# A change to a kernel

A Trainium2 kernel in raw Bass. Each change is traced through the code before it is run; then its result is given, and at the end why.

## The inputs

From the reference program:

~~~python
kernel_name = 'mk_macaron_d1_jaxref_r8_c6a4de'
~~~

The reference program's inputs, by name, type and shape:

~~~text
L0_attn_x: float32 [8, 1024, 128]
L0_attn_Wq: float32 [128, 128]
L0_attn_Wk: float32 [128, 128]
L0_attn_Wv: float32 [128, 128]
L0_attn_Wo: float32 [128, 128]
L0_attn_bo: float32 [128]
L0_ffn_Wg: float32 [8, 128, 512]
L0_ffn_Wu: float32 [8, 128, 512]
L0_ffn_Wd: float32 [8, 512, 128]
~~~

## The kernel

This version passes the check below. Parts that the changes do not touch are left out, as marked.

~~~python
from collections import defaultdict
from contextlib import ExitStack
import concourse.bass as bass
from concourse import mybir
P = 128
F32 = mybir.dt.float32
F16 = mybir.dt.float16
BF16 = mybir.dt.bfloat16
I32 = mybir.dt.int32
ALU = mybir.AluOpType
ACT = mybir.ActivationFunctionType
AX = mybir.AxisListType
LN_EPS = 1e-5
ATT_EPS = 1e-5
HEADS = 16
W_EXP = 4
MIN_EXP = 40
H_EXP = 2 * (7 + W_EXP + 1) - 15
EXP_MASK = 0x7F800000
# ... lines 20 to 26 left out
def macaron_program(nc, x_d, wq_d, wk_d, wv_d, wo_d, bo_d, wg_d, wu_d, wd_d, out_d):
    B, L, E = x_d.shape
    X, _, FF = wg_d.shape
    D = E // HEADS
    T = 512
    TT = T // P
    BB = L // T
    NB = B * BB
# ... lines 35 to 52 stand in the diff
    seg_of = {fb: s for s, fb in enumerate(segs)}
    NS = len(segs)
    NU = NS * NC
    parts = [(s, CUTS[z], CUTS[z + 1]) for z in range(NZ) for s in range(2)] + [(s, 0, NC) for s in range(2, NS)]
    units = [(s, c) for s, c0, c1 in parts for c in range(c0, c1)]
    starts, ends_at, u = [], [], 0
    for s, c0, c1 in parts:
# ... lines 60 to 64 left out
    NF, N_ALL = seg_end[0], seg_end[1]
    assert B == 8 and len(seg_of) == 2 * NB
    pe_at, act_at, dve_at, pool_at, sp_at = (defaultdict(list) for _ in range(5))
    load, pair, held = defaultdict(int), {}, {}
# ... lines 69 to 78 left out
    def vector(t, kind, i, n, two=False):
# ... lines 80 to 97 left out
    def take(t, kind, i, then=None):
# ... lines 99 to 106 left out
    def layer_norm(t, i, of):
# ... lines 108 to 113 left out
        act_at[t + TT].append((of + "hi", i))
        t = gpsimd(t + TT + 1, of + "lo", i, 1)
        sp_at[t].append((of + "T", i))
        normed[of] = t
        return t + 1
    evacs = []
    def results(t, e):
# ... lines 121 to 127 stand in the diff
        return units.index((0, SL * x))
    for x in range(X):
        for w, lead in (("g", -6), ("u", -5), ("d", 0)):
            t = LATE.get((w, x), max(first_use(x) + lead, 0))
            if x or w == "d":
                act_at[t].append(("w" + w + "_hi", x))
                if (w, x) in VECTOR_LOW:
# ... lines 135 to 138 left out
    for t, kind, i in MAXIMA:
        dve_at[t].append((kind, i))
        load[t] += SPARE
    for t, i in SPREADS:
        held[t - 1] = held[t] = ("spread", i)
        pe_at[t].append(("spread", i))
    def blocks_of(b):
# ... lines 146 to 155 stand in the diff
            for e in range(2, 2 * NZ - 1):
                results(ends_at[e] + LAG + 1, e)
        elif s > 1:
            layer_norm(NC * s - NORM_LEAD, s, "")
        if 0 < s < NS - 1:
            t = results(seg_end[s] + LAG + 1, s + 2 * NZ - 2)
# ... lines 162 to 209 left out
        for half in range(2):
# ... lines 211 to 213 left out
        for half in range(2):
# ... lines 215 to 265 left out
    owed.update({5: 1, 6: 1, 21: 1})
    down_in, made = defaultdict(list), 0
    for t in range(LAG, LAST):
        while made < min(NU, t - LAG + 1 - owed[t]) and not (t == made + LAG and made in starts):
            down_in[t].append(made)
            made += 1
    assert made == NU
# ... lines 273 to 279 stand in the diff
    with ExitStack() as ctx:
        def sb(name, shape, dt=F32):
            return ctx.enter_context(nc.sbuf_tensor(name, shape, dt))
        wg_hi, wg_lo = sb("wg_hi", [P, NC * P], F16), sb("wg_lo", [P, NC * P], F16)
        wu_hi, wu_lo = sb("wu_hi", [P, NC * P], F16), sb("wu_lo", [P, NC * P], F16)
        wd_hi, wd_lo = sb("wd_hi", [P, NC * P], F16), sb("wd_lo", [P, NC * P], F16)
        x_tok = sb("x_tok", [P, NB * TT, E])
        n_raw = NC * P
# ... lines 288 to 291 left out
        raw_g, raw_u, raw_d = (arena[:, i * n_raw:(i + 1) * n_raw] for i in range(3))
# ... lines 293 to 312 left out
        xn_hi, xn_lo, xa_hi, xa_lo = xn[:, :, 0, :], xn[:, :, 1, :], xa[:, :, 0, :], xa[:, :, 1, :]
        xn_tok = sb("xn_tok", [P, 2, T])
        half_tok = sb("half_tok", [P, 4, 2, T], F16)
        stats = sb("stats", [P, 4, TT, 6])
        mean_var = sb("mean_var", [P, 4, TT, 2])
        var_eps, rstd = sb("var_eps", [P, 4, TT]), sb("rstd", [P, 4, TT])
        shift = sb("shift", [P, 4, TT])
        minus_half = sb("minus_half", [P, TT])
        ident, ones = sb("ident", [P, P]), sb("ones", [P, P])
        ident_half = sb("ident_half", [P, P], BF16)
        watt_raw = [sb(f"w{w}_raw", [P, P]) for w in "qkvo"]
        watt_half, watt_turned = sb("watt_half", [P, 8, P], F16), sb("watt_turned", [P, 8, P], F16)
# ... lines 325 to 347 stand in the diff
        rep_d = nc.dram_tensor("rep_scratch", (B, 2, P, L), F32, kind="Internal").ap()
        term_d = nc.dram_tensor("term_scratch", (B, D, P, P), F32, kind="Internal").ap()
        turn_d = nc.dram_tensor("turn_scratch", (NE + NB, T, E), F32, kind="Internal").ap()
        rden_d = nc.dram_tensor("rden_scratch", (B, HEADS, L), F32, kind="Internal").ap()
        sems = {}
        def sem(name):
            if name not in sems:
                sems[name] = ctx.enter_context(nc.semaphore(name))
            return sems[name]
# ... lines 357 to 362 left out
        def x_flat(blk):
            return x_block(blk).rearrange("p t e -> p (t e)")
        def cols(j, n=T):
            return slice(j * n, (j + 1) * n)
        def by_vector(w, x):
            return x == 0 and w != "d" or (w, x) in VECTOR_LOW
        def low_of(w, x):
# ... lines 370 to 378 stand in the diff
        @block.sync
        def _(sp):
            def load_x(blk):
                sp.dma_start(x_block(blk), block_rows(x_rows, blk)).then_inc(sem(f"x_in{blk}"), 16)
            def turn_out(kind, i, to):
                sp.wait_ge(sem("turn"), evac[kind, i])
                for k in range(P // Q32):
                    sp.dma_start(turn_d[to, :, cols(k, Q32)].rearrange("(s p) n -> p s n", p=Q32),
                                 turn_sb[cols(k, Q32), :].rearrange("p (s n) -> p s n", n=Q32)
# ... lines 388 to 394 stand in the diff
                else:
# ... lines 396 to 406 stand in the diff
                sp.dma_start(watt_raw[i][:, :], src).then_inc(sem(f"watt_in{i}"), 16)
            sp.dma_start(bo_col, bo_d.rearrange("(e a) -> e a", a=1)).then_inc(sem("bo_in"), 16)
            for blk in range(2, NB):
                load_x(blk)
            for n in range(FIRST, LAST):
                for kind, i in sp_at[n]:
                    if kind == "T":
                        sp.wait_ge(sem("lo"), i - 1)
# ... lines 415 to 432 left out
                    elif kind == "k_rep":
# ... lines 434 to 438 left out
                        sp.dma_start(ring("k_rep", i), src.to_broadcast([HEADS, D, L])).then_inc(sem(f"k_rep{i % NR}"), 16)
                    elif kind == "q_rep":
# ... lines 441 to 445 left out
                        sp.dma_start(ring("q_rep", i), src.to_broadcast([HEADS, D, L])).then_inc(sem(f"q_rep{i % NR}"), 16)
# ... lines 447 to 460 left out
                    elif kind == "rden_load":
                        sp.wait_ge(sem("rden_store"), 16 * (i + 1))
                        src = rden_d[i, :, :].rearrange("h (a t) -> h a t", a=1)
                        sp.dma_start(rden, src.to_broadcast([HEADS, D, L])).then_inc(sem("rden_load"), 16)
# ... lines 465 to 472 left out
                    elif kind == "out":
                        blk = segs[parts[i][0]][1]
                        if i < NE - 1:
                            sp.wait_ge(sem("resid"), 16 * (i + 1))
                            sp.dma_start(block_rows(out_rows, blk), x_block(blk)).then_inc(sem("out"), 16)
                        else:
                            for half in range(2):
                                sp.wait_ge(sem("resid_last"), half + 1)
                                sp.dma_start(block_rows(out_rows, blk)[:, cols(half, TT // 2), :],
                                             x_block(blk)[:, cols(half, TT // 2), :]).then_inc(sem("out"), 16)
            sp.wait_ge(sem("out"), 16 * (NB + 1))
        @block.tensor
        def _(pe):
            def take_turn(kind, i):
                before = turn[kind, i] - 1
                if before >= 0:
                    was, k = turns[before]
# ... lines 490 to 512 stand in the diff
                pe.wait_ge(sem("xn_hi"), 1)
                for w, high, banks in (("g", wg_hi, gate_ps), ("u", wu_hi, up_ps)):
                    for n in range(NG):
                        if n == 0:
                            pe.wait_ge(sem(f"w{w}_first"), 1)
# ... lines 518 to 525 stand in the diff
                        pe.matmul(banks[n][:, :], high[:, cols(n, P)], xn_lo[:, 0, :], start=False, stop=False)
            def gate_high(n):
                s, c = units[n]
                i, bank = s % NX, gate_ps[n % NG]
                if c == 0:
                    pe.wait_ge(sem("lo_first"), 2) if s == 1 else pe.wait_ge(sem(f"xn_T{i}"), 16 * (s // NX))
                if s == 0 and c % SL == 0:
                    pe.wait_ge(sem("wg_hi"), c // SL + 1)
# ... lines 534 to 537 left out
            def gate_low(n):
                s, c = units[n]
                if s == 0 and c % SL == 0:
                    pe.wait_ge(low_of("g", c // SL), low_count("g", c // SL))
                pe.matmul(gate_ps[n % NG][:, :], wg_lo[:, cols(c, P)], xn_hi[:, s % NX, :], start=False, stop=True
                          ).then_inc(sem("gate"), 1)
            def up(n):
                s, c = units[n]
                i, bank = s % NX, up_ps[n % NUP]
                if s == 0 and c % SL == 0 and n:
                    pe.wait_ge(sem("wu_hi"), c // SL + 1)
                if n >= NF + NUP:
                    pe.wait_ge(sem("h_lo"), n - NUP - NF + 1)
# ... lines 551 to 555 left out
                if s == 0 and c % SL == 0:
                    pe.wait_ge(low_of("u", c // SL), low_count("u", c // SL))
                pe.matmul(bank[:, :], wu_lo[:, cols(c, P)], xn_hi[:, i, :], start=False, stop=True).then_inc(sem("up"), 1)
            def down(n):
                s, c = units[n]
                i = n % NH
                pe.wait_ge(sem("h_lo"), n - NF + 1) if n >= NF else pe.wait_ge(sem("h_lo_first"), n + 1)
                if s == 0 and c % SL == 0:
                    pe.wait_ge(sem("wd_hi"), c // SL + 1)
                if n == 0:
                    pe.wait_ge(sem("lo_first"), 2)
# ... lines 567 to 571 left out
                if s == 0 and c % SL == 0:
                    pe.wait_ge(low_of("d", c // SL), low_count("d", c // SL))
# ... lines 574 to 582 left out
            pe.wait_ge(sem("pool_half"), 1)
            idle(WARM[0])
            pe.wait_ge(sem("pool_const"), 1)
            spread(0)
            idle(WARM[1])
            norm_T(0)
            idle(WARM[2])
# ... lines 590 to 595 stand in the diff
                    gate_low(n)
                if 0 <= n < NU:
                    up(n)
                for kind, i in pe_at[n]:
                    if kind == "spread":
                        spread(i)
                for i in down_in[n]:
                    down(i)
                for kind, i in pe_at[n]:
                    if kind == "out_T":
                        take_turn(kind, i)
                        for t in range(TT):
                            if t % 2 == 0:
                                pe.wait_ge(sem("down_evac"), i + 1 + t // 2)
                            made = pe.transpose((misc_ps, gate_ps[0])[t // 2][:, cols(t, P)], down_sb[:, cols(t, P)], ident[:, :])
                            if t % 2:
                                made.then_inc(sem("out_T"), 1)
# ... lines 613 to 625 left out
                    elif kind == "wo":
                        pe.wait_ge(sem("out_lo"), i // BB + 1)
                        take_turn(kind, i)
                        j = cols(i % BB)
                        pe.matmul(misc_ps[:, :], watt_hi[3], out_hi[:, j], start=True, stop=False)
                        pe.matmul(misc_ps[:, :], watt_hi[3], out_lo[:, j], start=False, stop=False)
                        pe.matmul(misc_ps[:, :], watt_lo[3], out_hi[:, j], start=False, stop=True
                                  ).then_inc(sem("wo"), 1)
                    elif kind == "watt_spread":
# ... lines 635 to 650 stand in the diff
                    act.activation(raw[:, cols(x, FF)], raw[:, cols(x, FF)], ACT.Copy, scale=scale[of[z]]
                                   ).then_inc(sem(f"w{w}_scaled"), 1)
            def silu(n):
                act.wait_ge(sem("gate"), n + 1)
                if n >= 3:
                    act.wait_ge(sem("h"), n - 2)
                act.activation(silu_sb[:, n % 3, :], gate_ps[n % NG][:, :], ACT.Silu, scale=unscale[G[group(n)]]
                               ).then_inc(sem("silu"), 1)
            def high(n):
# ... lines 660 to 662 left out
                act.activation(h_hi[:, n % NH, :], up_ps[n % NUP][:, :] if n >= NF else h_sb(n), ACT.Copy).then_inc(sem("h_hi"), 1)
            def down_evac(e):
# ... lines 665 to 667 left out
                act.wait_ge(sem("out_scale"), min(e // 2, NZ) + 1)
                if e < NE - 1:
                    act.activation(down_sb[:, :], down_ps[:, :], ACT.Copy, scale=out_scale[min(e // 2, NZ)]).then_inc(sem("down_evac"), 1)
                else:
                    for half in range(2):
                        act.activation(down_sb[:, cols(half, T // 2)], down_ps[:, cols(half, T // 2)], ACT.Copy,
# ... lines 674 to 690 stand in the diff
                if 0 <= n < NU:
                    silu(n)
                if 0 <= n - 1 < NU:
                    high(n - 1)
                for kind, i in act_at[n]:
                    if kind == "wg_hi":
                        weight_high("g", wg_hi, raw_g, G, i)
# ... lines 698 to 701 left out
                    elif kind == "norm":
                        k, t = divmod(i, TT)
                        if t == 0:
                            act.wait_ge(sem("shift"), k + 1)
                            act.wait_ge(sem("lo"), k - 2) if k > 2 else act.wait_ge(sem("norm_T"), k)
                        norm(segs[k][1], t, k % 2, "norm")
                    elif kind == "xn_hi":
# ... lines 709 to 715 stand in the diff
                    elif kind == "att_norm":
                        a, t = divmod(i, TT)
                        if t == 0:
# ... lines 719 to 725 stand in the diff
                            act.wait_ge(sem(f"xa_T{i % BB}"), 16 * (i // BB))
                        act.activation(half_tok[:, 2 + i % 2, 0, :], xn_tok[:, 1, :], ACT.Copy).then_inc(sem("att_hi"), 1)
                    elif kind == "k_evac":
                        b, j = divmod(i, BB)
                        act.wait_ge(sem("proj_k"), i + 1)
                        if b:
# ... lines 732 to 735 left out
                        act.activation(kl[:, cols(j)], misc_ps[:, :], ACT.Relu, scale=unscale[K]).then_inc(sem("k_evac"), 1)
                    elif kind == "q_evac":
# ... lines 738 to 743 left out
                        act.activation(ql[:, cols(j)], misc_ps[:, :], ACT.Relu, scale=unscale[Q]).then_inc(sem("q_evac"), 1)
                    elif kind == "v_evac":
# ... lines 746 to 749 left out
                        act.activation(v_T[:, cols(b % 2 * BB + j)], misc_ps[:, :], ACT.Copy).then_inc(sem("v_evac"), 1)
                    elif kind == "out_hi":
                        act.wait_ge(sem("att_out"), BB * (i // BB + 1))
                        j = cols(i % BB)
                        act.activation(out_hi[:, j], num[:, j], ACT.Copy).then_inc(sem("out_hi"), 1)
                    elif kind == "wo_evac":
                        act.wait_ge(sem("wo"), i + 1)
                        act.wait_ge(sem("turn"), evac["wo", i] - 1)
                        if i == 0:
                            act.wait_ge(sem("bo_in"), 16)
                            act.wait_ge(sem("out_unscale"), 1)
# ... lines 761 to 767 left out
                    elif kind == "den_eps":
                        act.wait_ge(sem("den"), 2 * (i + 1))
                        act.activation(den_all[:, :], den_all[:, :], ACT.Identity, bias=att_eps).then_inc(sem("den_eps"), 1)
# ... lines 771 to 775 left out
        def _(dve):
            def norm_stats(blk, k, out):
                for t in range(TT):
                    made = dve.bn_stats(stats[:, k, t, :], x_tok[:, blk * TT + t, :])
                made.then_inc(sem(out), 1)
            def norm_aggr(k, done, value, out):
                dve.wait_ge(sem(done), value)
                for t in range(TT):
                    made = dve.bn_aggr(mean_var[:, k, t, :], stats[:, k, t, :])
                made.then_inc(sem(out), 1)
# ... lines 786 to 806 stand in the diff
                    made = dve.tensor_scalar(unscale[j], pow2[j], 2.0 ** -MIN_EXP, 2.0 ** -W_EXP, ALU.max, ALU.mult)
                made.then_inc(sem("scale_step"), 1)
                chain["scale"] += 1
                dve.wait_ge(sem("scale_step"), chain["scale"])
# ... lines 811 to 829 stand in the diff
                dve.wait_ge(sem("up"), n + 1)
                if n in starts[0:2 * NZ:2]:
                    dve.wait_ge(sem("h_first"), group(n) + 1)
                elif n == N_ALL:
                    dve.wait_ge(sem("h_scales"), 1)
                if NHF <= n < NF:
                    dve.wait_ge(sem("h_lo_first"), n - NHF + 1)
                dve.scalar_tensor_tensor(up_ps[n % NUP][:, :] if n >= NF else h_sb(n), silu_sb[:, n % 3, :],
                                         (h_scale if n >= N_ALL else h_first)[group(n)],
                                         up_ps[n % NUP][:, :],
                                         ALU.mult, ALU.mult).then_inc(sem("h"), 1)
            def low(n):
                dve.wait_ge(sem("h_hi"), n + 1)
                dve.tensor_tensor(h_lo[:, n % NH, :], up_ps[n % NUP][:, :], h_hi[:, n % NH, :], ALU.subtract
                                  ).then_inc(sem("h_lo"), 1)
            def turn_squares(kind, i):
                if evac[kind, i] > 1:
                    dve.wait_ge(sem("turn_out"), 16 * (P // Q32) * (evac[kind, i] - 1))
                dve.transpose(turn_sb[:, :], down_sb[:, :]).then_inc(sem("turn"), 1)
            chain = {"scale": 0}
# ... lines 850 to 870 stand in the diff
                if NF <= n - 1 < NU:
                    low(n - 1)
# ... lines 873 to 879 stand in the diff
                        weight_low("u", wu_hi, wu_lo, raw_u, U, i)
                    elif kind == "wd_lo":
# ... lines 882 to 895 stand in the diff
                        for z in range(NZ):
                            made = dve.tensor_scalar(h_scale[z], out_scale[z], out_rec, h_first[z], ALU.mult, ALU.mult)
                        made.then_inc(sem("h_scales"), 1)
                    elif kind == "xn_lo":
                        dve.wait_ge(sem("xn_hi"), i + 1)
                        dve.tensor_tensor(xn_lo[:, i, :], down_ps[:, :], xn_hi[:, i, :], ALU.subtract
                                          ).then_inc(sem("lo_first"), 1)
                    elif kind == "stats":
                        f, blk = segs[i]
                        if f == 1:
                            dve.wait_ge(sem(f"x_in{blk}"), 16)
                        else:
                            dve.wait_ge(sem("att_resid"), 16 * (blk + 1))
# ... lines 909 to 917 left out
                    elif kind == "resid":
                        for half in range(2):
                            x, bank = x_flat(segs[-1][1])[:, cols(half, T // 2)], (misc_ps, gate_ps[0])[half]
                            dve.wait_ge(sem("out_T"), half + 1)
                            dve.tensor_tensor(x, bank[:, cols(half, T // 2)], x, ALU.add).then_inc(sem("resid_last"), 1)
                    elif kind == "att_stats":
                        dve.wait_ge(sem("resid"), 16 * (seg_of[1, i] + 2 * NZ - 1))
# ... lines 925 to 954 left out
                    elif kind == "den":
                        b, half = divmod(i, 2)
# ... lines 957 to 959 left out
                        dve.tensor_reduce(den_all[:, cols(half, P // 2)], rden.rearrange("p (d t) -> p t d", d=D)[:, cols(half, P // 2), :],
                                          AX.X, ALU.add).then_inc(sem("den"), 1)
                    elif kind == "recip":
                        b, half = divmod(i, 2)
                        dve.wait_ge(sem("den_eps"), b + 1)
                        dve.reciprocal(den_all[:, cols(half, P // 2)], den_all[:, cols(half, P // 2)]).then_inc(sem("recip"), 1)
# ... lines 966 to 970 left out
                    elif kind == "watt_scale":
# ... lines 972 to 974 left out
                        dve.tensor_tensor(out_unscale, unscale[V], unscale[O], ALU.mult).then_inc(sem("out_unscale"), 1)
                    elif kind == "watt_lo":
                        dve.wait_ge(sem("watt_hi"), i + 1)
                        dve.scalar_tensor_tensor(watt_half[:, 4 + i, :], watt_raw[i][:, :], scale[Q + i], watt_half[:, i, :],
                                                 ALU.mult, ALU.subtract).then_inc(sem("watt_lo"), 1)
        @block.gpsimd
        def _(pool):
            def row_scale(k, of, i):
                pool.wait_ge(sem(of + "mean_var"), i + 1)
                pool.tensor_scalar(var_eps[:, k, :], mean_var[:, k, :, 1], LN_EPS, None, ALU.add).then_inc(sem("pool_step"), 1)
                pool.tensor_scalar(shift[:, k, :], mean_var[:, k, :, 0], -1.0, None, ALU.mult)
                chain["step"] += 1
                pool.wait_ge(sem("pool_step"), chain["step"])
                pool.tensor_tensor(rstd[:, k, :], var_eps[:, k, :], minus_half[:, :], ALU.pow).then_inc(sem("pool_step"), 1)
                chain["step"] += 1
                pool.wait_ge(sem("pool_step"), chain["step"])
                pool.tensor_tensor(shift[:, k, :], shift[:, k, :], rstd[:, k, :], ALU.mult).then_inc(sem(of + "shift"), 1)
            chain = {"step": 0}
            def weight_low(w, hi, lo, raw, x):
                pool.wait_ge(sem(f"w{w}_scaled"), low_count(w, x))
                pool.tensor_tensor(lo[:, cols(x, FF)], raw[:, cols(x, FF)], hi[:, cols(x, FF)], ALU.subtract
                                   ).then_inc(low_of(w, x), 1)
            def low(n):
# ... lines 998 to 1000 left out
                pool.tensor_tensor(h_lo[:, n % NH, :], h_sb(n), h_hi[:, n % NH, :], ALU.subtract).then_inc(sem("h_lo_first"), 1)
            pool.memset(ident[:, :], 0.0).then_inc(sem("pool_zero"), 1)
            pool.memset(ident_half[:, :], 0.0).then_inc(sem("pool_zero"), 1)
            pool.memset(ones[:, :], 1.0)
            pool.memset(att_eps, ATT_EPS)
            pool.memset(minus_half[:, :], -0.5).then_inc(sem("pool_half"), 1)
            pool.wait_ge(sem("pool_zero"), 2)
            for eye in (ident, ident_half):
                made = pool.affine_select(out=eye[:, :], in_=eye[:, :], compare_op=ALU.not_equal, fill=1.0,
# ... lines 1010 to 1023 stand in the diff
                for kind, i in pool_at[n]:
                    if kind == "wg_lo":
                        weight_low("g", wg_hi, wg_lo, raw_g, i)
                    elif kind == "wu_lo":
                        weight_low("u", wu_hi, wu_lo, raw_u, i)
                    elif kind == "wd_lo":
                        weight_low("d", wd_hi, wd_lo, raw_d, i)
                    elif kind == "resid":
                        blk = segs[parts[i][0]][1]
                        pool.wait_ge(sem("turn_out"), 16 * (P // Q32) * evac["down", i])
                        if i:
                            pool.wait_ge(sem("resid"), 16 * i)
                        pool.dma_start(x_block(blk), turn_d[i, :, :].rearrange("(t p) e -> p t e", p=P), accum_op=ALU.add
                                       ).then_inc(sem("resid"), 16)
# ... lines 1038 to 1041 left out
                    elif kind == "lo":
                        pool.wait_ge(sem("hi"), i - 1)
                        pool.tensor_tensor(half_tok[:, i % 2, 1, :], xn_tok[:, 0, :], half_tok[:, i % 2, 0, :], ALU.subtract
                                           ).then_inc(sem("lo"), 1)
                    elif kind == "att_lo":
                        pool.wait_ge(sem("att_hi"), i + 1)
                        pool.tensor_tensor(half_tok[:, 2 + i % 2, 1, :], xn_tok[:, 1, :], half_tok[:, 2 + i % 2, 0, :],
                                           ALU.subtract).then_inc(sem("att_lo"), 1)
# ... lines 1050 to 1055 left out
                    elif kind == "out_lo":
                        for j in range(BB):
                            pool.wait_ge(sem("out_hi"), BB * i + j + 1)
                            made = pool.tensor_tensor(out_lo[:, cols(j)], num[:, cols(j)], out_hi[:, cols(j)], ALU.subtract)
                        made.then_inc(sem("out_lo"), 1)
                    elif kind == "q_z":
# ... lines 1062 to 1064 left out
                        pool.tensor_tensor(ql[:, cols(j)], qa[:, cols(j)], kl[:, cols(j)], ALU.mult).then_inc(sem("q_z"), 1)
                    elif kind == "k_v":
# ... lines 1067 to 1073 left out
                        for j in range(BB):
                            pool.tensor_tensor(ring("kv", i)[:, cols(j)], ring("k_rep", i)[:, cols(j)],
                                               v_T[:, cols(b % 2 * BB + j)],
                                               ALU.mult).then_inc(sem("k_v"), 1)
# ... lines 1078 to 1093 left out
                    elif kind == "num_add":
# ... lines 1095 to 1097 left out
                        pool.dma_start(num, ring("kv", i), accum_op=ALU.add).then_inc(sem("num_add"), 16)
# ... lines 1099 to 1116 left out
~~~

## The check

Each version is built for the chip and then run in the instruction-level simulator with its race detector on. The run must end, and the outputs must be finite and agree with the reference within bounds. A version can fail by a data race, a semaphore race, a deadlock, NaN or inf, wrong values, a read of memory that it has not written, or a refusal by the build. The simulator fills memory that was never written with NaN and refuses most reads of bytes that still belong to an earlier tile.

## Change 1, to the kernel above

~~~diff
--- before.py
+++ after.py
@@ -35,18 +35,18 @@
     SL = FF // P
     NC = X * SL
     NP = 4
-    CUTS = (0, NC // NP, 2 * NC // NP, NC)
+    CUTS = (0, SL, 2 * SL, 4 * SL, NC)
     NZ = len(CUTS) - 1
     assert E == P and BB == 2 and FF % P == 0 and L % T == 0 and X % NP == 0
-    MAXIMA = [(1, "w_scale", 2), (4, "w_max", (0, 1)), (5, "w_max", (1, 1)),
-              (6, "w_max", (2, 1)), (11, "w_scale", 3), (16, "w_max", (0, 2)),
-              (17, "w_max", (0, 3)), (18, "w_max", (1, 2)), (19, "w_max", (1, 3)), (20, "w_max", (2, 2)),
-              (21, "w_max", (2, 3)), (21, "w_rows", 4), (25, "w_scale", 4), (40, "h_scales", 0)]
-    WARM = (20, 2, 6)
-    SPREADS = [(1, 2), (10, 3), (25, 4)]
-    LATE = {("g", 1): 0, ("u", 1): 1, ("d", 0): 2, ("d", 1): 6, ("g", 2): 12, ("u", 2): 13, ("g", 3): 14, ("u", 3): 15, ("d", 2): 17}
+    MAXIMA = [(1, "w_scale", 1), (3, "w_folds", 2), (6, "w_scale", 2), (8, "w_max", (0, 2)), (9, "w_max", (1, 2)), (10, "w_max", (2, 2)),
+              (12, "w_scale", 3), (16, "w_max", (0, 3)),
+              (17, "w_max", (0, 4)), (18, "w_max", (1, 3)), (19, "w_max", (1, 4)), (20, "w_max", (2, 3)),
+              (21, "w_max", (2, 4)), (21, "w_rows", 4), (25, "w_scale", 4), (40, "h_scales", 0)]
+    WARM = (12, 2, 3)
+    SPREADS = [(1, 1), (5, 2), (11, 3), (25, 4)]
+    LATE = {("d", 0): 2, ("g", 1): 6, ("u", 1): 7, ("d", 1): 9, ("g", 2): 13, ("u", 2): 14, ("g", 3): 15, ("u", 3): 16, ("d", 2): 17}
     VECTOR_LOW = {(w, x): SL * x + (16 if x >= 4 else 8) + v for w, v in (("g", -5), ("u", -4), ("d", 1)) for x in range(4 - (w == "d"), X)}
-    VECTOR_LOW.update({("g", 2): 13, ("d", 2): 18, ("d", 0): 2})
+    VECTOR_LOW.update({("g", 2): 14, ("d", 2): 18, ("d", 0): 2, ("u", 1): 7})
     order = [(1, 0), (1, 1), (1, 2), (1, 3), (2, 0), (1, 4), (2, 1), (1, 5), (2, 2), (1, 6), (1, 7)]
     order += [(2, b) for b in range(3, B)]
     segs = [(f, b * BB + j) for f, b in order for j in range(BB)]
@@ -121,7 +121,7 @@
         evacs.append((t - 1, "down", e))
         t = vector(t, "turn", e, T + 64)
         sp_at[t].append(("turn_out", e))
-        pool_at[t + 3 if e > 3 else NF + 2 * e].append(("resid", e))
+        pool_at[t + 3 if e > 2 * NZ - 3 else NF + e].append(("resid", e))
         return t + 6
     load.update({t: -(T + 64) for t in range(NF)})
     def first_use(x):
@@ -146,10 +146,9 @@
         return range(b * BB, (b + 1) * BB)
     for s, (f, blk) in enumerate(segs):
         if s == 1:
-            pe_at[1].append(("norm_T", 1))
-            act_at[1].append(("xn_hi", 1))
-            dve_at[1].append(("xn_lo", 1))
-            load[1] += T + 64
+            act_at[0].append(("xn_hi", 1))
+            dve_at[0].append(("xn_lo", 1))
+            load[0] += T + 64
             normed[""] = NF
             for e in range(2):
                 results(ends_at[e] + LAG + 1, e)
@@ -273,7 +272,7 @@
     consumer = {"out_T": "resid", "proj_k": "k_evac", "proj_q": "q_evac",
                 "proj_v": "v_evac", "wo": "wo_evac",
                 "watt_spread": "watt_scale", "spread": "w_scale"}
-    turns = [("spread", 0), ("spread", 1)]
+    turns = [("spread", 0)]
     turns += [held[t] for t in sorted(held) if held.get(t - 1) != held[t]]
     turn = {use: i for i, use in enumerate(turns)}
     evac = {(kind, i): n + 1 for n, (_, kind, i) in enumerate(sorted(evacs))}
@@ -325,23 +324,26 @@
         watt_hi, watt_lo = ([watt_turned[:, 4 * z + i, :] for i in range(4)] for z in range(2))
         den_all = sb("den_all", [P, HEADS * L // P])
         warm = sb("warm", [P, TT])
-        scal = sb("scal", [P, 96])
-        amax_part = sb("amax_part", [P, 3, 2])
-        amax_first = sb("amax_first", [P, 2, 2])
+        scal = sb("scal", [P, 104])
+        amax_part, fold = sb("amax_part", [P, 3, 2]), sb("fold", [P, 3, FF // 2])
         def col(i):
             return scal[:, i:i + 1]
         def cells(j, k, m=1):
-            return scal[:, 13 * j + k:13 * j + k + m]
-        amax_row, amax_all, pow2, scale, unscale = ([cells(j, k) for k in range(13)] for j in range(5))
-        G, U, DN, Q, K, V, O = (0, 3, 6), (1, 4, 7), (2, 5, 8), 9, 10, 11, 12
-        h_first, h_scale, gu_unscale = ([col(65 + NZ * j + z) for z in range(NZ)] for j in range(3))
-        out_scale, out_rec, att_eps = [col(74 + z) for z in range(NZ + 1)], col(78), col(79)
-        out_unscale, bo_col = col(80), col(81)
+            return scal[:, 16 * j + k:16 * j + k + m]
+        amax_row, amax_all, pow2, scale, unscale = ([cells(j, k) for k in range(16)] for j in range(5))
+        G, U, DN, Q, K, V, O = (0, 3, 6, 9), (1, 4, 7, 10), (2, 5, 8, 11), 12, 13, 14, 15
+        def zone(x):
+            return sum(SL * x >= cut for cut in CUTS[1:-1])
+        h_first, h_scale, gu_unscale = ([col(80 + NZ * j + z) for z in range(NZ)] for j in range(3))
+        out_scale, out_rec, att_eps = [col(92 + z) for z in range(NZ + 1)], col(97), col(98)
+        out_unscale, bo_col = col(99), col(100)
         def group(n):
             return sum(units[n][1] >= cut for cut in CUTS[1:-1])
         raw_of = (raw_g, raw_u, raw_d)
+        PIECES = [(0, 1), (1, 2), (2, 4), (4, 6), (6, 8)]
         def piece(w, i):
-            return raw_of[w][:, i * n_raw // NP:(i + 1) * n_raw // NP]
+            a, b = PIECES[i]
+            return raw_of[w][:, a * FF:b * FF]
         psum = [ctx.enter_context(nc.psum_tensor(f"bank{i}", [P, T], F32)) for i in range(8)]
         NG, NUP = 3, 3
         gate_ps, up_ps, down_ps, misc_ps = psum[0:3], psum[3:6], psum[6], psum[7]
@@ -370,9 +372,9 @@
             return sem(f"w{w}_lo" if by_vector(w, x) else f"w{w}_lo_pool")
         def low_count(w, x):
             return sum(by_vector(w, y) == by_vector(w, x) for y in range(x + 1))
-        SPREAD = [(0, 1), (1, 1), (2, 1), (3, 3), (6, 3)]
-        def top_half(value):
-            return value.bitcast(BF16)[:, 1:2].to_broadcast([P, P])
+        SPREAD = [(0, 2), (2, 1), (3, 3), (6, 3), (9, 3)]
+        def top_half(j):
+            return amax_row[j].bitcast(BF16)[:, 1:2].to_broadcast([P, P])
         def added(r):
             return 16 * (r // D * (D - 1) + r % D)
         block = ctx.enter_context(nc.Block())
@@ -388,7 +390,7 @@
                                  ).then_inc(sem("turn_out"), 16)
             load_x(0)
             def load_w(w, i):
-                pair = slice(i * X // NP, (i + 1) * X // NP)
+                pair = slice(*PIECES[i])
                 if w < 2:
                     sp.dma_start(piece(w, i).rearrange("p (x f) -> p x f", f=FF),
                                  (wg_d, wu_d)[w][pair, :, :].rearrange("x e f -> e x f")).then_inc(sem(f"w{w}_in{i}"), 16)
@@ -396,11 +398,10 @@
                     sp.dma_start(piece(w, i).rearrange("p (c e) -> p c e", e=E),
                                  wd_d[pair, :, :].rearrange("x (j p) e -> p (x j) e", p=P)).then_inc(sem(f"w{w}_in{i}"), 16)
             for w in range(2):
-                for x in range(X // NP):
-                    sp.dma_start(piece(w, 0)[:, cols(x, FF)], (wg_d, wu_d)[w][x, :, :]).then_inc(sem(f"w{w}_first{x}"), 16)
+                load_w(w, 0)
+            load_x(1)
             load_w(2, 0)
-            load_x(1)
-            for i in range(1, NP):
+            for i in range(1, len(PIECES)):
                 for w in range(3):
                     load_w(w, i)
             for i, src in enumerate((wq_d, wk_d, wv_d, wo_d)):
@@ -490,23 +491,19 @@
                     pe.wait_ge(sem(consumer[was]), k + 1)
             def spread(i):
                 k, m = SPREAD[i]
-                if i < 2:
-                    pe.wait_ge(sem("max_first"), 2 * (i + 1))
-                    values = [amax_first[:, i, x:x + 1] for x in range(2)]
-                else:
-                    pe.wait_ge(sem("w_row"), 1) if i == 4 else pe.wait_ge(sem("w_max"), (1, 4)[i - 2])
-                    values = [amax_row[k + j] for j in range(m)]
+                pe.wait_ge(sem("w_row"), 1) if i == 4 else pe.wait_ge(sem("w_max"), (2, 3, 4, 7)[i])
                 take_turn("spread", i)
-                for j, value in enumerate(values):
-                    made = pe.matmul(misc_ps[:, cols(j, P)], top_half(value), ident_half[:, :], start=True, stop=True)
+                for j in range(m):
+                    made = pe.matmul(misc_ps[:, cols(j, P)], top_half(k + j), ident_half[:, :], start=True, stop=True)
                 made.then_inc(sem("spread"), 1)
             def norm_T(s):
                 if s:
                     pe.wait_ge(sem("lo_first"), 1)
-                    pe.wait_ge(sem("norm_second"), 1)
-                else:
-                    pe.wait_ge(sem("norm"), TT)
-                for t in range(TT):
+                    pe.wait_ge(sem("norm_second"), 2)
+                    pe.wait_ge(sem("norm_late"), 4)
+                for t in (2, 3, 0, 1):
+                    if s == 0:
+                        pe.wait_ge(sem(("norm", "norm_late")[t // 2]), t % 2 + 1)
                     made = pe.transpose(down_ps[:, cols(t, P)], xn_tok[:, 0, cols(t, P)], ident[:, :])
                 made.then_inc(sem("norm_T"), 1)
             def firsts():
@@ -518,8 +515,6 @@
                         elif n == NG - 1:
                             pe.wait_ge(sem(f"w{w}_hi"), 1)
                         pe.matmul(banks[n][:, :], high[:, cols(n, P)], xn_hi[:, 0, :], start=True, stop=False)
-                    if w == "g":
-                        spread(1)
                 pe.wait_ge(sem("lo_first"), 1)
                 for high, banks in ((wg_hi, gate_ps), (wu_hi, up_ps)):
                     for n in range(NG):
@@ -590,6 +585,7 @@
             firsts()
             for n in range(NG):
                 gate_low(n)
+            norm_T(1)
             for n in range(FIRST, LAST):
                 if NG <= n < NU:
                     gate_high(n)
@@ -635,16 +631,19 @@
                         pe.wait_ge(sem("watt_row"), 4)
                         take_turn(kind, i)
                         for j in range(4):
-                            made = pe.matmul(misc_ps[:, cols(j, P)], top_half(amax_row[Q + j]), ident_half[:, :], start=True, stop=True)
+                            made = pe.matmul(misc_ps[:, cols(j, P)], top_half(Q + j), ident_half[:, :], start=True, stop=True)
                         made.then_inc(sem("watt_spread"), 1)
         @block.scalar
         def _(act):
-            def norm(blk, t, k, out):
-                act.activation(xn_tok[:, k // 2, cols(t, P)], x_tok[:, blk * TT + t, :], ACT.Identity,
+            def norm(blk, t, k, out, of=0):
+                act.activation(xn_tok[:, of, cols(t, P)], x_tok[:, blk * TT + t, :], ACT.Identity,
                                bias=shift[:, k, t:t + 1], scale=rstd[:, k, t:t + 1]).then_inc(sem(out), 1)
+            def less_mean(k):
+                act.wait_ge(sem("mean_var"), k + 1)
+                act.activation(shift[:, k, :], mean_var[:, k, :, 0], ACT.Copy, scale=-1.0).then_inc(sem("less_mean"), 1)
             def weight_high(w, hi, raw, of, x):
-                z = (x >= 2) + (x >= 4)
-                act.wait_ge(sem("w_scale"), 3 + z if z or w == "d" else 2)
+                z = zone(x)
+                act.wait_ge(sem("w_scale"), z + 2)
                 act.activation(hi[:, cols(x, FF)], raw[:, cols(x, FF)], ACT.Copy, scale=scale[of[z]]
                                ).then_inc(sem(f"w{w}_hi"), 1)
                 if not by_vector(w, x):
@@ -674,17 +673,21 @@
                                        scale=out_scale[NZ]).then_inc(sem("down_evac"), 1)
             act.wait_ge(sem("pool_half"), 1)
             act.activation(warm[:, :], minus_half[:, :], ACT.Silu)
+            less_mean(0)
             act.wait_ge(sem("shift"), 1)
-            for t in range(TT):
+            for t in range(2):
                 norm(0, t, 0, "norm")
             act.wait_ge(sem("norm_T"), 1)
             act.activation(xn_hi[:, 0, :], down_ps[:, :], ACT.Copy).then_inc(sem("xn_hi"), 1)
-            for w, hi, raw, of in (("g", wg_hi, raw_g, G), ("u", wu_hi, raw_u, U)):
-                act.wait_ge(sem("w_scale"), 1 + (w == "u"))
-                for half in range(2):
-                    j = cols(half, FF // 2)
-                    act.activation(hi[:, j], raw[:, j], ACT.Copy, scale=scale[of[0]]
-                                   ).then_inc(sem((f"w{w}_first", f"w{w}_hi")[half]), 1)
+            act.wait_ge(sem("w_scale"), 1)
+            for made, hi, raw, of, half in (("wg_hi", wg_hi, raw_g, G, 1), ("wu_first", wu_hi, raw_u, U, 0), ("wu_hi", wu_hi, raw_u, U, 1)):
+                j = cols(half, FF // 2)
+                act.activation(hi[:, j], raw[:, j], ACT.Copy, scale=scale[of[0]]).then_inc(sem(made), 1)
+            less_mean(1)
+            act.wait_ge(sem("shift"), 2)
+            act.wait_ge(sem("norm_T"), 1)
+            for t in range(2):
+                norm(1, t, 1, "norm_second")
             for n in range(FIRST, LAST):
                 if n - LAG in ends_at:
                     down_evac(ends_at.index(n - LAG))
@@ -709,7 +712,7 @@
                         act.wait_ge(sem("norm_T"), i + 1)
                         act.activation(xn_hi[:, i, :], down_ps[:, :], ACT.Copy).then_inc(sem("xn_hi"), 1)
                     elif kind == "hi":
-                        act.wait_ge(sem("norm"), TT * i)
+                        act.wait_ge(sem("norm"), TT * (i - 1) + 2)
                         if i >= 4:
                             act.wait_ge(sem(f"xn_T{i % NX}"), 16 * ((i - 2) // NX))
                         act.activation(half_tok[:, i % 2, 0, :], xn_tok[:, 0, :], ACT.Copy).then_inc(sem("hi"), 1)
@@ -719,7 +722,7 @@
                             act.wait_ge(sem("att_shift"), a + 1)
                             if a:
                                 act.wait_ge(sem("att_lo"), a)
-                        norm(a, t, 2 + a % 2, "att_norm")
+                        norm(a, t, 2 + a % 2, "att_norm", 1)
                     elif kind == "att_hi":
                         act.wait_ge(sem("att_norm"), TT * (i + 1))
                         if i >= BB:
@@ -786,21 +789,27 @@
             def piece_max(w, i, to):
                 dve.wait_ge(sem(f"w{w}_in{i}"), 16)
                 dve.tensor_reduce(to, piece(w, i), AX.X, ALU.max, apply_absolute_value=True).then_inc(sem("w_max"), 1)
-            def first_max(w, x):
-                dve.wait_ge(sem(f"w{w}_first{x}"), 16)
-                dve.tensor_reduce(amax_first[:, w, x:x + 1], piece(w, 0)[:, cols(x, FF)], AX.X, ALU.max, apply_absolute_value=True
-                                  ).then_inc(sem("max_first"), 1)
+            def norm_tiles(blk):
+                dve.wait_ge(sem("rstd_lead"), blk + 1)
+                dve.wait_ge(sem("less_mean"), blk + 1)
+                dve.tensor_tensor(shift[:, blk, :], shift[:, blk, :], rstd[:, blk, :], ALU.mult).then_inc(sem("shift"), 1)
+                if blk:
+                    dve.wait_ge(sem("norm_T"), 1)
+                for t in range(2, TT):
+                    dve.tensor_scalar(xn_tok[:, 0, cols(t, P)], x_tok[:, blk * TT + t, :], mean_var[:, blk, t, 0:1],
+                                      rstd[:, blk, t:t + 1], ALU.subtract, ALU.mult).then_inc(sem("norm_late"), 1)
             def row_maxima(i):
                 k, m = SPREAD[i]
-                dve.wait_ge(sem("w_max"), 10)
+                dve.wait_ge(sem("w_max"), 13)
                 dve.tensor_reduce(cells(0, k, m), amax_part[:, :, :], AX.X, ALU.max).then_inc(sem("w_row"), 1)
-            def take_scale(k, m, out, q=P):
-                dve.tensor_reduce(cells(1, k, m), misc_ps[:, 0:m * q].rearrange("p (m q) -> p m q", q=q), AX.X, ALU.max
-                                  ).then_inc(sem("scale_step"), 1)
+            def take_scale(k, m, out):
+                made = dve.tensor_reduce(cells(1, k, m), misc_ps[:, 0:m * P].rearrange("p (m q) -> p m q", q=P), AX.X, ALU.max)
+                made.then_inc(sem("scale_step"), 1)
                 chain["scale"] += 1
                 dve.wait_ge(sem("scale_step"), chain["scale"])
-                dve.tensor_scalar(cells(2, k, m).bitcast(I32), cells(1, k, m).bitcast(I32), EXP_MASK, None, ALU.bitwise_and
-                                  ).then_inc(sem("scale_step"), 1)
+                for j in range(k, k + m):
+                    made = dve.tensor_scalar(pow2[j].bitcast(I32), amax_all[j].bitcast(I32), EXP_MASK, None, ALU.bitwise_and)
+                made.then_inc(sem("scale_step"), 1)
                 chain["scale"] += 1
                 dve.wait_ge(sem("scale_step"), chain["scale"])
                 for j in range(k, k + m):
@@ -811,19 +820,19 @@
                 dve.reciprocal(cells(3, k, m), cells(4, k, m)).then_inc(sem(out), 1)
             def weight_scale(i):
                 dve.wait_ge(sem("spread"), i + 1)
-                take_scale(*SPREAD[i], "w_scale", 2 * P if i < 2 else P)
+                take_scale(*SPREAD[i], "w_scale")
             def group_scales(z):
-                dve.wait_ge(sem("w_scale"), 3 + z if z else 2)
+                dve.wait_ge(sem("w_scale"), 2 + z if z else 1)
                 dve.tensor_scalar(h_first[z], scale[G[z]], 2.0 ** -H_EXP, None, ALU.mult)
                 dve.tensor_scalar(gu_unscale[z], unscale[G[z]], unscale[U[z]], 0.5 * 2.0 ** H_EXP, ALU.mult, ALU.mult
                                   ).then_inc(sem("h_first"), 1)
             def group_out(z):
-                dve.wait_ge(sem("w_scale"), 3 + z)
+                dve.wait_ge(sem("w_scale"), 2 + z)
                 dve.wait_ge(sem("h_first"), z + 1)
                 dve.tensor_scalar(out_scale[z], gu_unscale[z], unscale[DN[z]], None, ALU.mult).then_inc(sem("out_scale"), 1)
             def weight_low(w, hi, lo, raw, of, x):
                 dve.wait_ge(sem(f"w{w}_hi"), x + 1)
-                dve.scalar_tensor_tensor(lo[:, cols(x, FF)], raw[:, cols(x, FF)], scale[of[(x >= 2) + (x >= 4)]], hi[:, cols(x, FF)],
+                dve.scalar_tensor_tensor(lo[:, cols(x, FF)], raw[:, cols(x, FF)], scale[of[zone(x)]], hi[:, cols(x, FF)],
                                          ALU.mult, ALU.subtract).then_inc(low_of(w, x), 1)
             def h(n):
                 dve.wait_ge(sem("silu"), n + 1)
@@ -850,21 +859,24 @@
             dve.wait_ge(sem("x_in0"), 16)
             norm_stats(0, 0, "stats")
             norm_aggr(0, "stats", 1, "mean_var")
-            first_max(0, 0)
-            first_max(0, 1)
-            first_max(1, 0)
+            for w in range(2):
+                piece_max(w, 0, amax_row[w])
+            norm_tiles(0)
             weight_scale(0)
-            first_max(1, 1)
-            weight_scale(1)
-            dve.wait_ge(sem("xn_hi"), 1)
-            dve.tensor_tensor(xn_lo[:, 0, :], down_ps[:, :], xn_hi[:, 0, :], ALU.subtract).then_inc(sem("lo_first"), 1)
-            weight_low("g", wg_hi, wg_lo, raw_g, G, 0)
+            dve.wait_ge(sem("w_scale"), 1)
+            j = cols(0, FF // 2)
+            dve.tensor_scalar(wg_hi[:, j], raw_g[:, j], scale[G[0]], None, ALU.mult).then_inc(sem("wg_first"), 1)
             dve.wait_ge(sem("x_in1"), 16)
             norm_stats(1, 1, "stats")
             norm_aggr(1, "stats", 2, "mean_var")
-            weight_low("u", wu_hi, wu_lo, raw_u, U, 0)
+            dve.wait_ge(sem("xn_hi"), 1)
+            dve.tensor_tensor(xn_lo[:, 0, :], down_ps[:, :], xn_hi[:, 0, :], ALU.subtract).then_inc(sem("lo_first"), 1)
             group_scales(0)
             piece_max(2, 0, amax_row[DN[0]])
+            dve.wait_ge(sem("wg_first"), 1)
+            weight_low("g", wg_hi, wg_lo, raw_g, G, 0)
+            norm_tiles(1)
+            weight_low("u", wu_hi, wu_lo, raw_u, U, 0)
             for n in range(FIRST, LAST):
                 if 0 <= n < NU:
                     h(n)
@@ -873,7 +885,7 @@
                 for kind, i in dve_at[n]:
                     if kind == "w_max":
                         w, j = i
-                        piece_max(w, j, amax_row[3 + w] if j == 1 else amax_part[:, w, j - 2:j - 1])
+                        piece_max(w, j, amax_row[3 * j + w] if j < 3 else amax_part[:, w, j - 3:j - 2])
                     elif kind == "wg_lo":
                         weight_low("g", wg_hi, wg_lo, raw_g, G, i)
                     elif kind == "wu_lo":
@@ -882,14 +894,18 @@
                         weight_low("d", wd_hi, wd_lo, raw_d, DN, i)
                     elif kind == "w_rows":
                         row_maxima(i)
+                    elif kind == "w_folds":
+                        k, m = SPREAD[i]
+                        dve.wait_ge(sem("fold"), 3)
+                        dve.tensor_reduce(cells(0, k, m), fold[:, :, :], AX.X, ALU.max).then_inc(sem("w_max"), 1)
                     elif kind == "w_scale":
                         weight_scale(i)
-                        if i > 2:
-                            group_scales(i - 2)
-                        group_out(i - 2)
+                        if i > 1:
+                            group_scales(i - 1)
+                        group_out(i - 1)
                     elif kind == "h_scales":
                         dve.wait_ge(sem("out_scale"), NZ)
-                        dve.tensor_reduce(out_scale[NZ], scal[:, 74:74 + NZ], AX.X, ALU.max).then_inc(sem("out_scale"), 1)
+                        dve.tensor_reduce(out_scale[NZ], scal[:, 92:92 + NZ], AX.X, ALU.max).then_inc(sem("out_scale"), 1)
                         dve.wait_ge(sem("out_scale"), NZ + 1)
                         dve.reciprocal(out_rec, out_scale[NZ]).then_inc(sem("out_rec"), 1)
                         dve.wait_ge(sem("out_rec"), 1)
@@ -1010,14 +1026,17 @@
                                           base=0, pattern=[[-1, P]], channel_multiplier=1)
             made.then_inc(sem("pool_const"), 1)
             pool.wait_ge(sem("pool_half"), 1)
-            row_scale(0, "", 0)
-            row_scale(1, "", 1)
-            pool.wait_ge(sem("norm_T"), 1)
-            pool.wait_ge(sem("shift"), 2)
-            for t in range(TT):
-                made = pool.tensor_scalar(xn_tok[:, 0, cols(t, P)], x_tok[:, TT + t, :], rstd[:, 1, t:t + 1],
-                                          shift[:, 1, t:t + 1], ALU.mult, ALU.add)
-            made.then_inc(sem("norm_second"), 1)
+            for k in range(2):
+                pool.wait_ge(sem("mean_var"), k + 1)
+                pool.tensor_scalar(var_eps[:, k, :], mean_var[:, k, :, 1], LN_EPS, None, ALU.add).then_inc(sem("pool_step"), 1)
+                chain["step"] += 1
+                pool.wait_ge(sem("pool_step"), chain["step"])
+                pool.tensor_tensor(rstd[:, k, :], var_eps[:, k, :], minus_half[:, :], ALU.pow).then_inc(sem("rstd_lead"), 1)
+            pool.wait_ge(sem("wu_lo"), 1)
+            for w in range(3):
+                pool.wait_ge(sem(f"w{w}_in1"), 16)
+                pool.tensor_tensor(fold[:, w, :], piece(w, 1)[:, 0:FF // 2], piece(w, 1)[:, FF // 2:FF], ALU.abs_max
+                                   ).then_inc(sem("fold"), 1)
             for n in range(FIRST, LAST):
                 if 0 <= n - 1 < NF:
                     low(n - 1)
~~~

### Trace

1. The diff, in order:
   - CUTS goes to four zones (NZ=4), with new MAXIMA, WARM, SPREADS, LATE and VECTOR_LOW.
   - The pool slot of early "resid" moves to NF+e.
   - Segment 1's xn_hi/xn_lo move to iteration 0, and norm_T(1) moves to the PE prelude.
   - `turns` starts with one spread.
   - `scal` widens to 104 columns; `fold` is new; `amax_first` goes.
   - PIECES, `zone`, SPREAD and `top_half(j)` are redefined, and the loads use five pieces.
   - `spread` thresholds and the tile order of norm_T change.
   - ACT gains `less_mean`, norms two tiles per lead block, and makes three of the four first halves.
   - DVE gains `norm_tiles`, a wg_hi half and `w_folds`.
   - Pool makes rstd only, then three `abs_max` folds.

2. Shapes. PIECES ends at 8, so X=8. `firsts` takes chunks 0 and 1 from the first half and chunk 2 from the second, so SL=4, FF=512, NC=32. CUTS = (0,4,8,16,32). The parts end at units 4, 8, 12, 16, 24, 32, 48, 64, so NF=48 and N_ALL=64.

3. Do columns of `scal` collide? The cells cover 0..79. With NZ=4, h_first is 80..83, h_scale 84..87, gu_unscale 88..91, out_scale 92..96, out_rec 97, att_eps 98, out_unscale 99, bo_col 100. `scal[:, 92:92 + NZ]` reads exactly the four zone scales. All lie inside 104.

4. The count of "w_max". The prelude gives 1, 2 (g0, u0) and 3 (d0); w_folds gives 4; j=2 gives 5..7; j=3 and j=4 give 13. `spread` waits (2,3,4,7) for i=0..3, and row_maxima waits 13. Index `3 * j + w` at j=2 gives 6..8, which SPREAD[3]=(6,3) reads. Folds fill 3..5, rows fill 9..11, and j-3 is 0 or 1 in amax_part. Every spread reads written columns.

5. The count of "w_scale". 1 is G0/U0, 2 is DN0, 3, 4 and 5 are zones 1, 2 and 3. weight_high waits z+2: 2 for d0, 3 for x=1, 4 for x=2, 5 for x=4. group_scales(z) waits 2+z, or 1 at z=0; group_out waits 2+z. MAXIMA i=1 calls only group_out(0), and i=2 calls group_scales(1) and group_out(1). h(8) needs h_first 2, made in iteration 6; h(16) needs 3, made in 12; h(32) needs 4, made in 25.

6. Can the prelude deadlock? DVE: mean_var 1, two maxima, `norm_tiles(0)` waits rstd_lead 1 (Pool, after mean_var 1) and less_mean 1 (ACT, after mean_var 1). PE spread(0) needs w_max 2, then norm_T(0) needs norm_late 2 and norm 2, both reachable. ACT makes xn_hi 1, then wg_hi/wu_hi after w_scale 1, then less_mean(1) on mean_var 2, which DVE reaches without that ACT step. DVE then meets xn_hi 1, wg_first 1, wg_hi 1, `norm_tiles(1)` on rstd_lead 2 and less_mean 2, then wu_hi 1. PE norm_T(1) needs lo_first 1, norm_second 2 and norm_late 4. No cycle.

7. norm_T(0) selects `("norm", "norm_late")[t // 2]`: t=2 waits late 1, t=3 late 2, t=0 norm 1, t=1 norm 2. Could a later increment meet these? norm_late 3 comes after `dve.wait_ge(sem("norm_T"), 1)`. "norm" rises above 2 only for segment 2, behind norm_T 2. Closed.

8. Does norm_T(1) overwrite down_ps or xn_tok too early? Readers of block 0 in down_ps are ACT (xn_hi) and DVE (xn_lo); lo_first 1 follows both. Both writers of xn_tok for block 1 wait norm_T 1. Then down(0) waits lo_first 2, after xn_lo(1). ACT norm of segment 2 waits norm_T 2. "hi" waits 4*(i-1)+2, 6 at i=2: two lead tiles plus four. It agrees.

9. Who writes shift and rstd? ACT writes shift by less_mean; DVE multiplies in place after less_mean and rstd_lead, then increments "shift"; ACT waits it. DVE reads mean_var it wrote itself; the Trainium skill warns that a same-engine read after a write needs a semaphore, and rstd_lead follows Pool's wait on mean_var, which supplies it. "shift" now has DVE increments 1 and 2 and Pool increments from 3; Pool first waits wu_lo 1, issued on DVE after norm_tiles(1). No mixed order.

10. The wg_hi halves: DVE writes 0..255 after `dve.wait_ge(sem("w_scale"), 1)`, ACT 256..511. weight_low waits both wg_first and wg_hi; PE chunk 0 waits wg_first and chunk 2 wg_hi. For wu both halves are ACT's in order.

11. Pool folds read piece(w, 1), 512 wide, in two 256-column SBUF halves; no PSUM. Could ACT's in-place scaling of raw g1/d1 race them? It waits w_scale 3, behind spread 2, w_max 4 and `dve.wait_ge(sem("fold"), 3)`. The fold values are nonnegative, so ALU.max is right. Growth is about 3 KiB per partition; the arena size is among the left-out lines, so no total is formed.

12. Weight order: ACT g: 6, 13, 15; u: 7, 14, 16; d: 2, 9, 17, all rising. (u,1) is now vector-made: DVE iteration 7 waits wu_hi 2 from ACT iteration 7; low_count gives 2 on wu_lo. g1 is Pool's first, count 1. Consistent. spread turns 1 to 4 are consumed at iterations 1, 6, 12, 25, each at or after its PE slot 1, 5, 11, 25.

13. Results: e 0,1; 2..6; then s=1 gives e=7. Early resid e=0..5 go to iterations 48..53, and e=6 lands after 49+LAG+3, above 53, so the chain `16 * i` stays in order. out_scale counts e//2+1: 1 is made at 1, 2 at 6, 3 at 12, 4 at 25, 5 at 40. Parts of four units leave only about three iterations for each "turn" before the next down_evac; the packing inside `vector` is left out. The load credit `-(T + 64)` per early iteration covers one turn each, which makes a delay beyond that unlikely.

14. Weighing: no printed line gives a fault. The riskiest new access is the block 1 transpose into down_ps, closed by `pe.wait_ge(sem("lo_first"), 1)` with norm_second and norm_late. What remains is unseen slot packing and SBUF room. The forecast is that the version passes.

Verdict before the run: it passes the check (chance of passing: 81 in 100).

### Result

The version was refused by the build.

~~~text
AssertionError: tensor_tensor on nc.gpsimd: abs_max with in0 dt.float32, in1 dt.float32 and out dt.float32 has no Pool-engine datapath: with a floating-point out the Pool engine runs only pow, or add, subtract and mult on floating-point inputs (neuron-cc: NCC_IBIR766 "the Pool engine only supports pow/add/subtract/mult for float TensorTensor", or NCC_IXCG966 / NCC_IXCG083 when in0 is a 32- or 64-bit integer); use nc.vector.tensor_tensor
  line 1133, in kernel: macaron_program(nc, *args, out)
  line 996, in macaron_program: @block.gpsimd
  line 1038, in _: pool.tensor_tensor(fold[:, w, :], piece(w, 1)[:, 0:FF // 2], piece(w, 1)[:, FF // 2:FF], ALU.abs_max
~~~

## Trying a fix

The message refuses `tensor_tensor` on the Pool engine: `ALU.abs_max` on float32 inputs with a float32 output, at its line 1038. With a floating-point output a Pool `tensor_tensor` runs only pow, or add, subtract and mult on floating-point inputs. The change added exactly that operation in the loop that fills `fold[:, w, :]`. No other printed Pool operation has this slip. The repair must put the absolute row maxima of `piece(w, 1)` for w = 0, 1, 2 into `amax_row[3]` to `amax_row[5]`, with one "w_max" increment so that `spread` still finds 4. Vector supports `tensor_reduce` with `apply_absolute_value=True` and already holds the "w_folds" slot. Reducing each piece there directly avoids a separate fold and its buffer. Pool keeps its wait on "wu_lo", which orders its later "shift" increments.

~~~diff
--- before.py
+++ after.py
@@ -326,5 +326,5 @@
         warm = sb("warm", [P, TT])
         scal = sb("scal", [P, 104])
-        amax_part, fold = sb("amax_part", [P, 3, 2]), sb("fold", [P, 3, FF // 2])
+        amax_part = sb("amax_part", [P, 3, 2])
         def col(i):
             return scal[:, i:i + 1]
@@ -897,6 +897,8 @@
                     elif kind == "w_folds":
                         k, m = SPREAD[i]
-                        dve.wait_ge(sem("fold"), 3)
-                        dve.tensor_reduce(cells(0, k, m), fold[:, :, :], AX.X, ALU.max).then_inc(sem("w_max"), 1)
+                        for w in range(m):
+                            dve.wait_ge(sem(f"w{w}_in1"), 16)
+                            made = dve.tensor_reduce(amax_row[k + w], piece(w, 1), AX.X, ALU.max, apply_absolute_value=True)
+                        made.then_inc(sem("w_max"), 1)
                     elif kind == "w_scale":
                         weight_scale(i)
@@ -1034,8 +1036,4 @@
                 pool.tensor_tensor(rstd[:, k, :], var_eps[:, k, :], minus_half[:, :], ALU.pow).then_inc(sem("rstd_lead"), 1)
             pool.wait_ge(sem("wu_lo"), 1)
-            for w in range(3):
-                pool.wait_ge(sem(f"w{w}_in1"), 16)
-                pool.tensor_tensor(fold[:, w, :], piece(w, 1)[:, 0:FF // 2], piece(w, 1)[:, FF // 2:FF], ALU.abs_max
-                                   ).then_inc(sem("fold"), 1)
             for n in range(FIRST, LAST):
                 if 0 <= n - 1 < NF:
~~~

The refused operation is gone, and Vector's reduction is the form that `piece_max` already uses. The loop increments "w_max" once after its last reduction, so the counts stay 4, then 7 and 13. The loads are issued in the prelude, and scaling of the raw weights still waits for the scale made from these maxima. Removing `fold` frees 3 KiB per partition. The remaining risk is a second fault in the new prelude or the left-out slot packing, which the build refusal hid. Chance of passing: 77 in 100.

The patched version passed the check.

The pass confirms that replacing the Pool folds with Vector reductions cures the refusal, and that the rest of the new schedule meets the check; the patched version was not run on a chip. It gives up one part of the change, Pool's share of the zone 1 maxima and its possible overlap: Vector now reduces three pieces of 512 columns instead of three folds of 256. The message itself points to `nc.vector.tensor_tensor`, which was not tried.

## Why change 1 failed

The rule comes from the message: a Pool `tensor_tensor` is judged by its ALU operation together with its dtypes, and shapes, semaphores and order play no part in this refusal. Before the change these lines were safe because the printed Pool `tensor_tensor` calls used only subtract, mult and pow, while absolute maxima were formed by `dve.tensor_reduce`.

On a chip. The build refuses this version, so no program exists and nothing reaches a chip.

The trace in hindsight. Step 11 went wrong. It says "Pool folds read piece(w, 1), 512 wide, in two 256-column SBUF halves; no PSUM", then tests the race and the sign of the values. It checked memory and shape, but assumed that Pool could execute the operation.

The printed code gave a warning, though not the rule. `ALU.abs_max` stands nowhere in the printed lines of the passing kernel. A first use of an operation on an engine needed its own legality check.

Step 14 called the block 1 transpose the riskiest access and so passed over the new instruction. Its "no printed line gives a fault" was false: the refused call is printed in the diff. The recounts in steps 4 and 5 agree with the code. Step 13's "unlikely" rests on packing it had not computed. The refused build could not test it; the patched version passed with the same slots, which shows no fault there.

To carry over. When a change adds a Pool `tensor_tensor` with a floating-point output, check the ALU operation itself as well as memory and shape: the build accepts only pow, or add, subtract and mult on floating-point inputs. An operation not used on that engine anywhere in the printed passing code deserves this check first.
